# A change to a kernel

A Trainium2 kernel in raw Bass. Each change is traced through the code before it is run; then its result is given, and at the end why.

## The inputs

From the reference program:

~~~python
kernel_name = 'mk_gnn_preln_d4_gnn_r16_3ef119'
~~~

The reference program's inputs, by name, type and shape:

~~~text
x: float32 [6250, 128]
src: int32 [100000]
dst: int32 [100000]
edge_attr_32: float32 [100000, 32]
edge_attr_32_n2: float32 [100000, 32]
edge_attr_64: float32 [100000, 64]
edge_attr_64_n2: float32 [100000, 64]
edge_type_16: int32 [100000]
edge_weight: float32 [100000]
L0_gnn_eps: float32 [1]
L1_gnn_W_node: float32 [128, 128]
L1_gnn_b_node: float32 [128]
L1_gnn_conv_weight: float32 [3, 128, 128]
L1_gnn_w_ih: float32 [384, 128]
L1_gnn_w_hh: float32 [384, 128]
L1_gnn_b_ih: float32 [384]
L1_gnn_b_hh: float32 [384]
L2_gnn_weight: float32 [8, 128, 128]
L2_gnn_comp: float32 [16, 8]
L2_gnn_attn_w1: float32 [320, 128]
L2_gnn_attn_b1: float32 [128]
L2_gnn_attn_w2: float32 [128, 1]
L2_gnn_attn_b2: float32 [1]
L2_gnn_update: float32 [128, 128]
L3_gnn_W: float32 [128, 128]
L3_gnn_b: float32 [128]
~~~

## The kernel

This version passes the check below. Parts that the changes do not touch are left out, as marked.

~~~python
from contextlib import ExitStack, nullcontext
import concourse.bass as bass
from concourse import mybir
ALU = mybir.AluOpType
ACT = mybir.ActivationFunctionType
AX = mybir.AxisListType
F32 = mybir.dt.float32
BF16 = mybir.dt.bfloat16
I32 = mybir.dt.int32
U32 = mybir.dt.uint32
P = 128
D = 128
N = 6250
E = 100000
GN = 4
NG = -(-N // (P * GN))
NT = NG * GN
NP = NT * P
BLK = -(-N // P)
PAD_NODE = BLK * P - 1
R, B = 16, 8
LAYERS = 3
DE, DA = 64, 32
NN_FULL = N // P
N_REST = N - NN_FULL * P
BANK = 512
LN_EPS = 1e-5
TB = 112
NB = 7
# ... lines 30 to 33 left out
S = ET + BLK - 1
RD = 32
# ... lines 36 to 42 left out
EW_P, EW_C = 125, 16
EW_N = E // EW_P
EW_CHUNKS = EW_N // EW_C
PB = 8
PLACES = ET // PB
QB = 16
CH = 4
KC = P // CH
HB = BLK + 1
# ... lines 52 to 66 left out
XT, XC = 3 * GN, 4
LN0, N0, G0, G1, G2, N2, N3 = range(7)
# ... lines 69 to 72 left out
def gnn_kernel(nc, a, out):
# ... lines 74 to 76 left out
    with ExitStack() as ctx:
        def sb(name, shape, dt=F32):
            return ctx.enter_context(nc.sbuf_tensor(name, shape, dt))
        def sem(name):
            return ctx.enter_context(nc.semaphore(name))
# ... lines 82 to 90 left out
        ps = ctx.enter_context(nc.psum_tensor("ps", [P, 8, BANK], F32))
# ... lines 92 to 98 left out
        before = sb("before", [P, P])
# ... lines 100 to 109 left out
        X = sb("X", [P, NT, D])
        HNA = sb("HNA", [P, NT, W1])
        HN = HNA[:, :, 0:D]
        HTA = sb("HTA", [P, NT * W1])
        HT = HTA[:, 0:NP]
        acc3 = HTA[:, :].rearrange("p (t c) -> p t c", c=W1)
        HG = sb("HG", [P, GN, D])
# ... lines 117 to 122 stand in the diff
        nmean = sb("nmean", [P, NT])
        rstd = sb("rstd", [P, NT])
        nbias = sb("nbias", [P, NT])
        mhalf = sb("mhalf", [P, GN])
        inv_s = sb("inv_s", [P, NT])
        big = sb("big", [P, R * D])
        G = sb("G", [P, RD, W1])
        M = sb("M", [P, MR, P])
# ... lines 131 to 141 left out
        cmp = gate[:, :].bitcast(BF16).rearrange("p (b s) -> p b s", s=SW)
        T = HTA[:, 0:SC * 3 * P].rearrange("p (c x) -> p c x", c=SC)
        T_i = T.bitcast(I32)
        T_w = gate[:, 0:SC * P].rearrange("p (c x) -> p c x", c=SC)
        E_w = gate[:, BANK:BANK + SC * P].rearrange("p (c x) -> p c x", c=SC)
# ... lines 147 to 154 left out
        hs_row = gate[0:TB, 0:NB * P].rearrange("p (b c) -> p b c", b=NB)
        hs_i = hs_row.bitcast(I32)
        hs_eq = gate[0:TB, NB * P:NB * P + NB * P // 2].bitcast(BF16).rearrange("p (b c) -> p b c", b=NB)
# ... lines 158 to 173 left out
        chunks = sb("chunks", [P, NB, P])
        sorting = sb("sorting", [P, QB * BLK * 2 + PB * BLK + PB * BLK * 2])
        Qb = sorting[:, 0:2 * QB * BLK].rearrange("p (q c) -> p q c", q=2)
        pq = sorting[:, 2 * QB * BLK:(2 * QB + 2 * PB) * BLK].rearrange("p (q c) -> p q c", q=2)
        oh = sorting[:, (2 * QB + 2 * PB) * BLK:(2 * QB + 3 * PB) * BLK].bitcast(BF16) \
            .rearrange("p (q c) -> p q c", q=2)
# ... lines 180 to 186 stand in the diff
        hi_m = sorting[:, 0:2 * B4 * P].rearrange("p (q k c) -> p q k c", q=2, k=B4)
        lo_m = sorting[:, 2 * B4 * P:4 * B4 * P].rearrange("p (q k c) -> p q k c", q=2, k=B4)
        above = gate[:, ET:ET + KC * HB].rearrange("p (k h) -> p k h", k=KC)
        cix_f = sb("cix_f", [P, KC])
        rel3 = hs_t
        ix_d = ix_src
        b3_i = w_l[:, :].bitcast(I32)
        key3 = sb("key3", [T3_TB, T3_NB])
        under = gate[0:T3_TB, 0:T3_NB * (BLK - 1)].rearrange("p (t h) -> p t h", t=T3_NB)
        t_buf = [g_flat[:, q * R * D:(q + 1) * R * D] for q in range(2)]
        w_node = sb("w_node", [P, D])
        b_node = sb("b_node", [P, 1])
# ... lines 199 to 208 left out
        bb3 = gate[:, 0:S3]
        of_b3 = gate[0:BLK, S3:2 * S3]
        own3 = gate[:, S3:2 * S3]
        end3 = gate[:, 2 * S3:3 * S3]
        pk3 = gate[:, 2 * S3:3 * S3].bitcast(I32)
        low3 = gate[:, 3 * S3:4 * S3].bitcast(I32)
        low3_f = gate[:, 2 * S3:3 * S3]
# ... lines 216 to 223 left out
        w3T = sb("w3T", [P, D])
        b3 = sb("b3", [P, D])
# ... lines 226 to 236 left out
        by_rel = sorting[:, 0:RD * R].rearrange("p (s r) -> p s r", r=R)
# ... lines 238 to 282 left out
        s_g = [sem(f"s_g{u}") for u in range(RD)]
        s_mm = sem("s_mm")
        s_add = sem("s_add")
        s_hold = [sem(f"s_hold{k}") for k in range(3)]
        s_var = sem("s_var")
        s_rs = sem("s_rs")
# ... lines 289 to 294 stand in the diff
        s_a4 = sem("s_a4")
        s_a5 = sem("s_a5")
        s_a6 = sem("s_a6")
        s_a7 = sem("s_a7")
        s_a8 = sem("s_a8")
        s_a9 = sem("s_a9")
        s_a10 = sem("s_a10")
# ... lines 302 to 306 left out
        per = {
            "ln": (1, 1, 0, 0, 1, 1, 0),
            "a1": (0, 1, 1, 1, 1, 0, 1),
            "a3": (0, 1, 3, 3, 3, 1, 1),
            "a4": (0, 1, 3, 3, 3, 0, 0),
            "a5": (0, 1, 1, 1, 1, 0, 0),
            "a6": (0, 1, 1, 1, 0, 0, 1),
            "a7": (0, 0, 0, 0, 1, 1, 0),
            "a8": (0, 0, 2, 2, 2, 0, 1),
# ... lines 316 to 322 stand in the diff
        def stores(phase):
            return b("hst", phase)
        def unrolled(stages):
            deep = max(lag for lag, _ in stages)
            for s in range(NG + deep):
                for lag, step in stages:
                    if 0 <= s - lag < NG:
                        step(s - lag)
        def rounds(eng, r0, r1):
            return nullcontext(r0) if r1 == r0 + 1 else eng.Fori(r0, r1)
        def group(t, g):
# ... lines 334 to 339 stand in the diff
            for c in range(c0, c1):
                t = i * GN + c // 4
                if t < BLK:
                    yield t, c % 4
        PARTS = ((0, 4), (4, 10), (10, 16))
        N_LOADS = 26
        block = ctx.enter_context(nc.Block())
        rows_of = h_rows.rearrange("(t p) d -> p t d", p=P)
        @block.sync
        def _(sp):
            for s in (s_hst, *s_ts):
                sp.sem_inc(s, 16)
            sp.wait_ge(s_pad, 1)
            for k in range(XC - 1):
                at = slice(k * XT, (k + 1) * XT)
                sp.dma_start(X[:, at, :], a["x"][k * XT * P:(k + 1) * XT * P].rearrange("(t p) d -> p t d", p=P)) \
                    .then_inc(s_x[k], 16)
            at = (XC - 1) * XT
            sp.dma_start(X[:, at:NN_FULL, :], a["x"][at * P:NN_FULL * P].rearrange("(t p) d -> p t d", p=P)) \
                .then_inc(s_x[XC - 1], 16)
            sp.dma_start(X[0:N_REST, NN_FULL, :], a["x"][NN_FULL * P:N]).then_inc(s_x[XC - 1], 16)
            def load(dst, src):
                sp.dma_start(dst, src).then_inc(s_w, 16)
# ... lines 363 to 365 left out
            load(w_node[:], a["L1_gnn_W_node"])
            load(b_node[:], a["L1_gnn_b_node"].rearrange("(p c) -> p c", c=1))
# ... lines 368 to 377 left out
            load(b3[:], row(a["L3_gnn_b"], P))
# ... lines 379 to 387 left out
            sp.dma_start(ew_flat[E:EP].rearrange("(p c) -> p c", p=11), zf[0:11, 0:32]).then_inc(s_ews, 16)
            sp.dma_start(by_src[0:ASIDE].rearrange("c k -> (c k)").rearrange("(p k c) -> p k c", p=P, c=T3_TB),
                         zf[:, 0:T3_TB].rearrange("p (k c) -> p k c", k=1).broadcast_to((P, T3_NB, T3_TB))) \
                .then_inc(s_zd, 16)
            with sp.Fori(0, NG) as i:
                sp.wait_ge(s_hg, b("ln", LN0) + i + 1)
                sp.dma_start(rows_of[:, bass.ds(i * GN, GN), :], group(HN, i)).then_inc(s_hst, 16)
            sp.wait_ge(s_tabc, 16 * 12)
            sp.wait_ge(s_list, 1)
            for k in range(2):
                sp.dma_start(rows_i[:, k], tab_i[:, k * P:(k + 1) * P].rearrange("(b p) c -> p b c", p=TB)) \
# ... lines 399 to 401 left out
            def ew_load(c, q):
                at = bass.ds(c * EW_C, EW_C)
                sp.dma_start(za[:, q, 0, :, :], z_dram[:, at, :]).then_inc(s_ewl[q], 16)
                sp.dma_start(za[:, q, 1, :, :], e_dram[:, at, :]).then_inc(s_ewl[q], 16)
            for q in range(2):
                ew_load(q, q)
            with sp.Fori(0, EW_CHUNKS // 2 - 1) as i:
                for q in range(2):
                    sp.wait_ge(s_ewc, 2 * i + q + 1)
                    ew_load(2 * i + 2 + q, q)
            sp.wait_ge(s_ewc, EW_CHUNKS)
            sp.dma_start(ew_flat[0:E].rearrange("(p c) -> p c", p=EW_P), ew_t).then_inc(s_ews, 16)
            def h_store(phase, src, ready, at):
# ... lines 415 to 421 stand in the diff
            q_of = q_flat.rearrange("(j c) -> j c", c=QB * BLK)
            def q_load(j, q):
                sp.dma_start(Qb[:, q, :], q_of[bass.ds(j, 1), :].broadcast_to((P, QB * BLK))) \
                    .then_inc(s_qld[q], 16)
            for q in range(2):
                q_load(q, q)
            for j in range(2, ET // QB):
                sp.wait_ge(s_pl, (j - 1) * (QB // PB))
                q_load(j, j % 2)
            for l in range(LAYERS - 1):
                h_store(G0 + l, lambda i: HS[:], s_a6, b("a6", G0 + l))
            t_out = t_rows.rearrange("(t p r) d -> p t (r d)", p=P, r=R)
            def table_out(h):
                def step(i):
                    for t in range(i * GN + 2 * h, min(BLK, i * GN + 2 * h + 2)):
                        for e in range(2):
                            sp.wait_ge(s_te[e], 1 + 2 * (t + 1))
                        sp.dma_start(t_out[:, t, :], t_buf[t % 2]).then_inc(s_ts[t % 2], 16)
                return step
            def rows_out(i):
                sp.wait_ge(s_hg, b("ln", G2) + i + 1)
                sp.dma_start(rows_of[:, i * GN:(i + 1) * GN, :], HG[:]).then_inc(s_hst, 16)
# ... lines 444 to 455 stand in the diff
                pool.sem_inc(s, 1)
            nc.gpsimd.iota(irow[:], [[1, P]], base=0, channel_multiplier=0,
                           allow_small_or_imprecise_dtypes=True)
            nc.gpsimd.iota(icol[:], [[0, 1]], base=0, channel_multiplier=1,
                           allow_small_or_imprecise_dtypes=True)
            nc.gpsimd.iota(tcol[:], [[TB, NB]], base=0, channel_multiplier=1,
# ... lines 462 to 472 left out
            def gather(to, table, ix):
                return nc.gpsimd.indirect_dma_start(to, None, table, bass.IndirectOffsetOnAxis(ap=ix, axis=0))
# ... lines 475 to 479 left out
            def deviation(phase, i):
                at = slice(i * GN, (i + 1) * GN)
                pool.wait_ge(s_var, b("ln", phase) + i + 1)
                nc.gpsimd.tensor_tensor(rstd[:, at], var_e[:, at], mhalf[:], ALU.pow).then_inc(s_rs, 1)
                pool.wait_ge(s_rs, b("ln", phase) + i + 1)
                nc.gpsimd.tensor_tensor(nbias[:, at], nmean[:, at], rstd[:, at], ALU.mult).then_inc(s_ln, 1)
            placed = [0]
            def scatter(n):
                for c in range(placed[0], min(CHUNKS, placed[0] + n)):
                    v, k = divmod(c, KC)
                    nc.gpsimd.indirect_dma_start(
                        by_src, bass.IndirectOffsetOnAxis(ap=cix[:, c:c + 1], axis=0),
# ... lines 492 to 495 left out
            for i in range(NG):
# ... lines 497 to 501 left out
            pool.wait_ge(s_hst, 16 * stores(N0))
            gather_pass(PASS_L0, 0, S, h_rows, ix_src)
            pool.wait_ge(s_ews, 32)
            pool.wait_ge(s_cnt, 1)
            for i in range(NG):
                deviation(N0, i)
                if i < SC:
# ... lines 509 to 515 stand in the diff
                    pool.wait_ge(s_zd, 16)
                    pool.wait_ge(s_cix, done)
                    pool.wait_ge(s_part, 2 + done)
                for i in range(NG):
                    if per["ln"][ph]:
                        deviation(ph, i)
                    scatter(SCT[ph])
            pool.wait_ge(s_hst, 16 * b("hst", N2))
# ... lines 524 to 537 left out
            for i in range(NG):
                deviation(N2, i)
            pool.wait_ge(s_list, 2)
            pool.wait_ge(s_hst, 16 * stores(N3))
            gather_pass(PASS_L3, 0, S3, h_rows, ix_d)
        @block.tensor
        def _(pe):
# ... lines 545 to 548 left out
            def mm(dst, lhsT, rhs, start=True, stop=True):
                return nc.tensor.matmul(dst, lhsT, rhs, start=start, stop=stop, skip_group_check=True)
            def one_round(k, r, n, extra=None, steps=RD):
                for u in range(steps):
# ... lines 553 to 559 left out
                    mm(ps[:, u % SLOTS, 0:n], M[:, u % MR, :], G[:, u, 0:n]).then_inc(s_mm, 1)
# ... lines 561 to 567 left out
            def staircase(k0, k1, tb, nb, steps):
                unit()
                for c in range(SC):
                    for t in range(nb):
                        mm(ps[:, k1, c:c + 1], cmp[0:tb, t, c * P:(c + 1) * P], ones_b[0:tb, 0:1],
                           start=t == 0, stop=t == nb - 1)
                for t in range(nb):
                    mm(two[:, k0, 0:BANK], ones_b[0:tb, :], cmp[0:tb, t, 0:BANK], start=t == 0, stop=t == nb - 1)
                    last = mm(two[:, k0, BANK:steps], ones_b[0:tb, :], cmp[0:tb, t, BANK:steps],
                              start=t == 0, stop=t == nb - 1)
                last.then_inc(s_tr, 1)
            def by_step(k, of):
                for c in range(SC):
                    last = nc.tensor.transpose(two[:, k, c * P:(c + 1) * P], of(c), ident[:])
                return last
            def by_edge(k, tiles):
                unit()
                for t in range(NB):
                    at = t * TB if t < 4 else BANK + (t - 4) * TB
                    last = nc.tensor.transpose(two[:, k, at:at + TB], tiles[:, t, :], ident[0:TB, 0:TB])
                last.then_inc(s_tr, 1)
            def turn(dst, src, done):
                for j in range(GN):
                    last = nc.tensor.transpose(ps[:, dst, j * P:(j + 1) * P], src(j), ident[:])
                last.then_inc(done, 1)
            def new_h(j):
                return dS[:, j * P:(j + 1) * P]
            for s in (s_a1, s_a3, s_a5, s_a9, s_pm):
# ... lines 596 to 598 left out
            for k in range(3):
                last = by_step(k, lambda c: T[:, c, k * P:(k + 1) * P])
# ... lines 601 to 609 left out
            nc.tensor.transpose(ps[:, 7, 0:D], l3_raw, ident[:]).then_inc(s_tr, 1)
            unit()
            for l in range(LAYERS):
                last = mm(ps[:, 4 + l, 0:3 * D], convT[:, l, :], ihT)
            last.then_inc(s_tr, 1)
            gather_pass(PASS_L0, SORT_AT, NRD, D)
# ... lines 616 to 631 stand in the diff
                last = mm(ps[0:BLK, 6, v:v + 1], cnt[:, 0:BLK, v], ones[0:TB, 0:1])
            last.then_inc(s_tr, 1)
            unit()
            for v in range(NB):
                to = ps[0:TB, 7, v * BLK:(v + 1) * BLK]
                mm(to, before[0:TB, 0:TB], cnt[:, 0:BLK, v], stop=False)
                mm(to, wide[:, 0, v, 0:TB], before4[:, 0:BLK], start=False)
            for v in range(NB):
                mm(ps[:, 6, v * HB:(v + 1) * HB], wide[:, 0, v, :], before[0:BLK, 0:HB])
                to = ps[:, 5, v * HB:(v + 1) * HB]
                mm(to, wide[:, 1, v, :], before[0:BLK, 0:HB], stop=False)
                mm(to, pre_w[:, v, :], ident[0:BLK, 0:HB], start=False)
            mm(ps[:, 4, 0:BLK], all_w, before[0:BLK, 0:BLK])
            mm(ps[0:BLK, 4, BLK:HB], before[0:BLK, 0:BLK], c_all[:]).then_inc(s_tr, 1)
            unit()
            by_step(1, lambda c: E_w[:, c, :]).then_inc(s_tr, 1)
            def place(r, u):
                v = u // PB
                j = (r - PLACE_AT) * (RD // PB) + v
                if u % PB == 3 and not (isinstance(j, int) and j >= PLACES):
                    pe.wait_ge(s_oh, j + 1)
                    mm(ps[:, 4 + v % 2, 0:PB * BLK], before_b[:], oh[:, v % 2, :]).then_inc(s_rk, 1)
            def order(i, rr, u):
# ... lines 655 to 658 left out
                if isinstance(i, int) and 2 * i + part >= NB:
# ... lines 660 to 666 left out
                ins = mm(ps[:, 6 + part, 0:P], hi_m[:, t // B4 % 2, t % B4, :], lo_m[:, t // B4 % 2, t % B4, :],
                         start=c == 0, stop=c == TB - 1)
                if t % B4 == B4 - 1:
                    ins.then_inc(s_pm, 1)
# ... lines 671 to 673 left out
            for l in range(LAYERS):
                pe.wait_ge(s_a10, b("a10", G0 + l))
# ... lines 676 to 680 left out
                elif k == PASS_L1 + 1:
                    with pe.Fori(0, 2) as i:
# ... lines 683 to 688 left out
                def gru_in(i):
                    pe.wait_ge(s_a2, b("a2", ph) + i)
                    turn(4, lambda j: HN[:, bass.ds(i * GN + j, 1), :].rearrange("p t d -> p (t d)"), s_a1)
                def gru_gates(i):
                    pe.wait_ge(s_a4, b("a4", ph) + 3 * i - 2)
# ... lines 694 to 697 left out
                    pe.wait_ge(s_a2, b("a2", ph) + i + 1)
                    mm(bank(0), wc[:, l, 0:D], aT, start=False).then_inc(s_a3, 1)
                    mm(bank(2), wc[:, l, 2 * D:3 * D], aT).then_inc(s_a3, 1)
                    pe.wait_ge(s_a4, b("a4", ph) + 3 * i - 1)
                    mm(bank(1), hhT[:, D:2 * D], feat(i), stop=False)
                    mm(bank(1), wc[:, l, D:2 * D], aT, start=False).then_inc(s_a3, 1)
                def gru_back(i):
                    pe.wait_ge(s_a8, b("a8", ph) + 2 * i + 2)
                    if l < LAYERS - 1:
                        pe.wait_ge(s_a6, b("a6", ph) + i)
                    else:
                        pe.wait_ge(s_a7, b("a7", G2) + i)
                        if i >= 3:
                            pe.wait_ge(s_a10, b("a10", G2) + i - 2)
                    turn(5, new_h, s_a5)
                def next_in(i):
                    pe.wait_ge(s_hg, b("ln", G2) + i + 1)
                    pe.wait_ge(s_a7, b("a7", G2) + min(NG, i + 3))
                    turn(5, lambda j: HG[:, j, :], s_a9)
                def table(part):
                    def step(i):
                        pe.wait_ge(s_a10, b("a10", G2) + i + 1)
                        for t, c in table_parts(i, *PARTS[part]):
                            pe.wait_ge(s_te[1 - c % 2], 1 + 2 * t + c // 2)
                            mm(bank(6 + c % 2), HT[:, t * P:(t + 1) * P], big[:, c * BANK:(c + 1) * BANK]) \
                                .then_inc(s_tm, 1)
                    return step
                if l < LAYERS - 1:
                    unrolled([(0, gru_in), (0, gru_gates), (1, gru_back)])
                else:
                    unrolled([(1, gru_back), (0, gru_in), (4, table(0)), (0, gru_gates), (4, table(1)),
                              (3, next_in), (4, table(2))])
            unit()
            for c, w in ((0, D), (1, D), (2, 2 * DA)):
                last = nc.tensor.transpose(ps[0:w, 4, c * R:(c + 1) * R], erps[:, c * D:c * D + w],
                                           ident[0:R, 0:R])
            last.then_inc(s_tr, 1)
            unit()
            for c, w in ((0, D), (1, D), (2, 2 * DA)):
                last = mm(ps[0:R, 5, 0:D], erT[0:w, c, :], aw1[0:w, c, :], start=c == 0, stop=c == 2)
            last.then_inc(s_tr, 1)
            unit()
            mm(ps[:, 4, 64:64 + R], ones[0:R, :], adiag[:]).then_inc(s_tr, 1)
# ... lines 741 to 743 left out
            for k in range(2):
                mm(two[:, 2 + k, 0:BANK], bounds_w[:, k, :], of_b3[:, 0:BANK])
                last = mm(two[:, 2 + k, BANK:S3], bounds_w[:, k, :], of_b3[:, BANK:S3])
            last.then_inc(s_tr, 1)
# ... lines 748 to 752 left out
            def n2_mm(i):
                pe.wait_ge(s_a7, b("a7", N2) + i)
                for j in range(GN):
                    last = mm(ps[:, 0, j * D:(j + 1) * D], HT[:, bass.ds((i * GN + j) * P, P)], upd[:])
                last.then_inc(s_a3, 1)
            unrolled([(0, n2_mm)])
            pe.wait_ge(s_a7, b("a7", N3))
            gather_pass(PASS_L3, 0, FULL3, W1)
            one_round(PASS_L3, FULL3, W1, steps=S3 - FULL3 * RD)
# ... lines 762 to 774 stand in the diff
        def _(dve):
            V = nc.vector
            class Chain:
                def __init__(self, s):
                    self.s, self.base, self.k, self.at = s, 0, 0, 0
                def __call__(self, ins):
                    self.k += 1
                    ins.then_inc(self.s, 1)
                    dve.wait_ge(self.s, self.at + self.base + self.k)
                def turn(self, i, steps):
                    self.k, self.at = 0, i * steps
                def leave(self, turns, steps):
                    assert self.k == steps
                    self.base, self.k, self.at = self.base + turns * steps, 0, 0
                def part(self, turns, steps, rest):
                    assert self.k == rest
                    self.base, self.k, self.at = self.base + turns * steps + rest, 0, 0
            link, first, norm, last = Chain(s_v), Chain(s_v0), Chain(s_v1), Chain(s_v2)
# ... lines 793 to 797 left out
            def ready(ins):
                ins.then_inc(s_rdy, 1)
# ... lines 800 to 802 left out
            for s in (s_var, s_a6, s_a7, s_a8, s_te[1]):
# ... lines 804 to 809 left out
            V.memset(X[:, NN_FULL:NT, :], 0.0).then_inc(s_pad, 1)
# ... lines 811 to 819 left out
            def steps_of(key, tb, nb, steps, k0, k1, to_b, to_bb):
                for t in range(nb):
                    ins = V.tensor_scalar(cmp[0:tb, t, :], srow[0:tb, :], key[0:tb, t:t + 1], None, ALU.is_gt)
                ready(ins)
                unit_done()
                V.tensor_scalar(tix[:], ps[:, k1, 0:SC], float(tb * nb - 1), None, ALU.min).then_inc(s_tix, 1)
                link(V.scalar_tensor_tensor(to_bb, two[:, k0, 0:steps], -1.0, srow[:, 0:steps], ALU.mult, ALU.add))
# ... lines 827 to 830 left out
            link(V.tensor_tensor(key_f[0:TB, :], key_f[0:TB, :], tcol[0:TB, :], ALU.add))
            steps_of(key_f, TB, NB, S, 0, 4, b_i[:], bb)
            def norm_step(ph, i):
                norm.turn(i, 2)
                dve.sem_inc(s_hold[1], 1)
                for j in range(GN):
                    ins = V.bn_stats(bst[:, j, :], X[:, bass.ds(i * GN + j, 1), :].rearrange("p t d -> p (t d)"))
                norm(ins)
                dve.sem_inc(s_hold[1], 1)
                for j in range(GN):
                    ins = V.bn_aggr(mv[:, j, :], bst[:, j, :])
                norm(ins)
                V.tensor_scalar(var_e[:, bass.ds(i * GN, GN)], mv[:, :, 1], LN_EPS, None, ALU.add)
                V.tensor_scalar(nmean[:, bass.ds(i * GN, GN)], mv[:, :, 0], -1.0, None, ALU.mult) \
                    .then_inc(s_var, 1)
            def xg(i):
                return group(X, i).rearrange("p j d -> p (j d)")
# ... lines 848 to 867 left out
            with dve.Fori(0, NG) as i:
                dve.wait_ge(s_hg, b("ln", LN0) + i + 1)
                V.scalar_tensor_tensor(xg3(i), group(HN, i), eps1[:], xg3(i), ALU.mult, ALU.add).then_inc(s_init, 1)
            dve.wait_ge(s_init, NG)
            def build(k, slot, s, of, weight):
                at = of[:, bass.ds(s, 1)]
                if weight is None:
                    ins = V.tensor_scalar(M[:, slot, :], irow[:], at, None, ALU.is_equal)
                else:
                    ins = V.tensor_scalar(M[:, slot, :], irow[:], at, weight[:, bass.ds(s, 1)],
                                          ALU.is_equal, ALU.mult)
                ins.then_inc(s_m, 1)
# ... lines 880 to 882 left out
            def one_round(k, r, ahead, acc, n, of, weight, blocks, extra=None, steps=RD):
# ... lines 884 to 887 left out
                for u in range(steps):
# ... lines 889 to 893 left out
                    to = acc[:, bass.ds(at_b[u], 1), 0:n].rearrange("p t d -> p (t d)")
                    V.tensor_tensor(to, to, ps[:, u % SLOTS, 0:n], ALU.add).then_inc(s_add, 1)
# ... lines 896 to 902 left out
            def ew_chunk(c, q, turn):
                dve.wait_ge(s_ewl[q], 32 * (turn + 1))
                link(V.tensor_tensor(za[:, q, 0, :, :], za[:, q, 0, :, :], za[:, q, 1, :, :], ALU.mult))
                link(V.tensor_reduce(ew_r[:], za[:, q, 0, :, :], AX.X, ALU.add))
                V.tensor_copy(ew_t[:, bass.ds(c * EW_C, EW_C)], ew_r[:]).then_inc(s_ewc, 1)
            def weigh_and_count(r, u):
                i = r - SORT_AT
                if u == 0:
                    link.turn(i, 6)
                if u % 16 == 7:
                    ew_chunk(i * 2 + u // 16, u // 16, i)
                if u % 16 == 13:
                    h = i * 2 + u // 16
                    link(V.tensor_scalar(hs_eq, hs_row, srow[0:TB, bass.ds(h, 1)], None, ALU.is_equal))
                    V.tensor_reduce(cnt[:, bass.ds(h, 1), :].rearrange("p h b -> p (h b)"), hs_eq, AX.X, ALU.add)
            lead_in(PASS_L0, rel, w_l)
            gather_pass(PASS_L0, 0, SORT_AT, X, D, rel, w_l, b_i)
            def from_pair(to, k):
                V.tensor_copy(to[:, 0:4 * TB], two[:, k, 0:4 * TB])
                return V.tensor_copy(to[:, 4 * TB:ET], two[:, k, BANK:BANK + ET - 4 * TB])
# ... lines 923 to 927 left out
            ready(V.scalar_tensor_tensor(rows[:, 0], rows[:, 0], 2.0 * P, rows[:, 1], ALU.mult, ALU.add))
# ... lines 929 to 939 left out
            ready(V.tensor_copy(w3T[:], ps[:, 7, 0:D]))
            unit_done()
            V.tensor_copy(wc[:], ps[:, 4:4 + LAYERS, 0:3 * D])
            V.tensor_tensor(b_rz[:], b_ih[:, 0:2], b_hh[:, 0:2], ALU.add)
            V.tensor_copy(eix_u[:], eix[:]).then_inc(s_eix, 1)
            link.leave(1, link.k)
            gather_pass(PASS_L0, SORT_AT, NRD, X, D, rel, w_l, b_i, weigh_and_count)
            link.leave(NRD - SORT_AT, 6)
            signal(s_cnt)
# ... lines 949 to 961 stand in the diff
            signal(s_rdy)
            unit_done()
            link(V.tensor_scalar(c_i[:], ps[0:BLK, 6, 0:NB], CH - 1.0, None, ALU.add))
            link(V.tensor_single_scalar(c_i[:], c_i[:], 2, ALU.logical_shift_right))
            link(V.tensor_copy(c_f[:], c_i[:]))
            V.tensor_reduce(c_all[:], c_f[:], AX.X, ALU.add)
            link(V.memset(c_pre[:, 0:1], 0.0))
            for v in range(1, NB):
                link(V.tensor_tensor(c_pre[:, v:v + 1], c_pre[:, v - 1:v], c_f[:, v - 1:v], ALU.add))
            link(V.tensor_scalar(c_rest[:], c_f[:], -1.0, c_all[:], ALU.mult, ALU.add))
            V.tensor_copy(wide[:, 0], lanes(c_f[:], BLK, P))
            V.tensor_copy(wide[:, 1], lanes(c_rest[:], BLK, P))
            V.tensor_copy(pre_w, lanes(c_pre[:], BLK, P))
# ... lines 975 to 981 left out
            V.tensor_tensor(bounds[:, 1:2], c_all[:], ps[0:BLK, 4, BLK:HB], ALU.add)
# ... lines 983 to 991 left out
            def relation(r, u):
                if r < R and u % 4 == 0:
                    at = big[:, r * D:(r + 1) * D]
                    m = u // 4
                    c = comp_b[:, r * B + m:r * B + m + 1]
                    if m == 0:
                        link(V.tensor_scalar(at, basis[:, m, :], c, None, ALU.mult))
                    else:
                        link(V.scalar_tensor_tensor(at, basis[:, m, :], c, at, ALU.mult, ALU.add))
            def one_hots(j, v):
                hs = hs_t[:, bass.ds(j * PB, PB)].rearrange("p (k c) -> p k c", c=1).broadcast_to((P, PB, BLK))
                of = srow[:, 0:BLK].rearrange("p (k c) -> p k c", k=1).broadcast_to((P, PB, BLK))
                to = oh[:, v % 2, :].rearrange("p (k c) -> p k c", k=PB)
                V.tensor_tensor(to, of, hs, ALU.is_equal).then_inc(s_oh, 1)
            def place(r, u):
# ... lines 1007 to 1009 left out
                if u == 0:
                    link.turn(i, 8)
                if isinstance(j, int) and j >= PLACES:
# ... lines 1013 to 1015 left out
                if u % PB == 6:
                    q, half = v // 2, v % 2
                    at = pq[:, half, :]
                    dve.wait_ge(s_rk, j + 1)
                    dve.wait_ge(s_qld[q], 16 * (i + 1))
                    V.tensor_tensor(at, ps[:, 4 + half, 0:PB * BLK],
                                    Qb[:, q, half * PB * BLK:(half + 1) * PB * BLK], ALU.add).then_inc(s_pl, 1)
# ... lines 1023 to 1025 left out
                    V.tensor_copy(pos[:, bass.ds(j * PB, PB)], pos_f[:]).then_inc(s_pos, 1)
            def places(j, q):
                at = bass.ds(j * B4, B4)
                row = irow[:].rearrange("p (k c) -> p k c", k=1).broadcast_to((P, B4, P))
                for t, to, done in ((hi_f, hi_m, s_hi), (lo_f, lo_m, s_lo)):
                    V.tensor_tensor(to[:, q], row, lanes(t[:, at], P, P), ALU.is_equal).then_inc(done, 1)
            def chunk_places(v):
# ... lines 1033 to 1037 left out
                V.tensor_tensor(cix[:, bass.ds(v * KC, KC)], cix_f[:], ccol[:], ALU.add).then_inc(s_cix, 1)
# ... lines 1039 to 1048 left out
            for l in range(LAYERS):
# ... lines 1050 to 1061 left out
                dve.wait_ge(s_zero, 1 + NG * l)
# ... lines 1063 to 1076 left out
                def gru_n(i):
                    first.turn(i, 3)
                    dve.wait_ge(s_a3, b("a3", ph) + 3 * i + 2)
                    dve.wait_ge(s_a4, b("a4", ph) + 3 * i + 1)
                    first(V.scalar_tensor_tensor(tS, bank(3), b_hh[:, 2:3], rS, ALU.add, ALU.mult))
                    V.tensor_tensor(tS, tS, bank(2), ALU.add).then_inc(s_a8, 1)
                def gru_h(i):
                    dve.wait_ge(s_a4, b("a4", ph) + 3 * i + 3)
                    dve.wait_ge(s_a5, b("a5", ph) + i)
                    if l < LAYERS - 1:
                        dve.wait_ge(s_a10, b("a10", ph) + i)
                    first(V.tensor_tensor(dS, feat(i), nS, ALU.subtract))
                    first(V.tensor_tensor(dS, dS, zS, ALU.mult))
                    V.tensor_tensor(dS, dS, nS, ALU.add).then_inc(s_a8, 1)
                def gru_x(i):
                    dve.wait_ge(s_a5, b("a5", ph) + i + 1)
# ... lines 1093 to 1096 left out
                def table_even(part):
                    def step(i):
                        for t, c in table_parts(i, *PARTS[part]):
                            if c % 2 == 0:
                                dve.wait_ge(s_tm, 4 * t + c + 1)
                                dve.wait_ge(s_ts[t % 2], 16 * (1 + t // 2))
                                V.tensor_copy(t_buf[t % 2][:, c * BANK:(c + 1) * BANK], bank(6)).then_inc(s_te[1], 1)
# ... lines 1104 to 1127 left out
            def attention(r):
                at = bass.ds(r * RD, RD)
# ... lines 1130 to 1133 left out
                V.tensor_reduce(a_l[:, at], by_rel, AX.X, ALU.add).then_inc(s_aw, 1)
# ... lines 1135 to 1146 left out
            dve.wait_ge(s_zero, 1 + NG * LAYERS)
# ... lines 1148 to 1153 left out
            link(V.tensor_reduce(key3[:], under, AX.X, ALU.add))
            link(V.tensor_tensor(key3[:], key3[:], tcol3[:], ALU.add))
# ... lines 1156 to 1160 left out
            link(V.scalar_tensor_tensor(bb3, bb3, -1.0, srow[:, 0:S3], ALU.mult, ALU.add))
            V.scalar_tensor_tensor(end3, bb3, -float(P), two[:, 3, 0:S3], ALU.mult, ALU.add)
            link(V.scalar_tensor_tensor(own3, bb3, -float(P), two[:, 2, 0:S3], ALU.mult, ALU.add))
# ... lines 1164 to 1182 left out
            def n2_x(i):
                first.turn(i, 2)
                dve.wait_ge(s_a3, b("a3", N2) + i + 1)
                for j in range(GN):
                    at = bass.ds(i * GN + j, 1)
                    ins = V.scalar_tensor_tensor(tS[:, j * D:(j + 1) * D], ps[:, 0, j * D:(j + 1) * D],
                                                 HNA[:, at, D:W1].rearrange("p t d -> p (t d)"),
                                                 HNA[:, at, 0:D].rearrange("p t d -> p (t d)"), ALU.mult, ALU.add)
                first(ins)
                V.sem_inc(s_a7, 1)
                first(V.scalar_tensor_tensor(xg(i), tS, 0.0, xg(i), ALU.max, ALU.add))
                norm_step(N2, i)
            unrolled([(0, n2_x)])
            first.leave(NG, 2)
            norm.leave(NG, 2)
            lead_in(PASS_L3, rel3, None)
            dve.wait_ge(s_zero, 1 + NG * (LAYERS + 1))
            with dve.Fori(0, FULL3) as r:
                one_round(PASS_L3, r, RD, acc3, W1, rel3, None, b3_i)
            one_round(PASS_L3, FULL3, 0, acc3, W1, rel3, None, b3_i, steps=S3 - FULL3 * RD)
            dve.wait_ge(s_add, SLOTS + PASS_L3 * S + S3)
# ... lines 1204 to 1225 stand in the diff
            def hold(s, value):
                act.wait_ge(s, value)
                act.sem_inc(s_hold[2], 1)
            for s in (s_hg, s_a2, s_a4, s_a10, s_te[0]):
                act.sem_inc(s, 1)
            act.sem_inc(s_part, 2)
# ... lines 1232 to 1238 left out
            def tile_table(to, name):
                act.dma_start(to[0:FULL, :], a[name][0:FULL * P].rearrange("(t c) -> t c", c=P)).then_inc(s_tabc, 16)
                act.dma_start(to[FULL:FULL + 1, 0:REST],
# ... lines 1242 to 1250 left out
            def normalise(ph, dst, free=None):
                def step(i):
                    hold(s_ln, b("ln", ph) + i + 1)
                    if free:
                        free(i)
                    for j in range(GN):
                        ins = A.activation(dst(i, j), X[:, bass.ds(i * GN + j, 1), :].rearrange("p t d -> p (t d)"),
                                           ACT.Relu, bias=nbias[:, bass.ds(i * GN + j, 1)],
                                           scale=rstd[:, bass.ds(i * GN + j, 1)])
                    ins.then_inc(s_hg, 1)
                return step
            def into_hn(i, j):
                return HN[:, bass.ds(i * GN + j, 1), :].rearrange("p t d -> p (t d)")
            def into_hg(i, j):
                return HG[:, j, :]
            unrolled([(0, normalise(LN0, into_hn))])
            act.wait_ge(s_init, NG)
            act.wait_ge(s_hst, 16 * stores(N0))
            zeros = zf[:, 0:1].rearrange("p (t c) -> p t c", t=1)
            A.copy(HNA[:], zeros.broadcast_to((P, NT, W1))).then_inc(s_zero, 1)
            def copy_in(ph):
# ... lines 1272 to 1279 stand in the diff
                    if ph in (G0, G1, G2):
# ... lines 1281 to 1293 stand in the diff
                    act.wait_ge(s_lo, j + 1)
                    q = (part * (TB // B4) + c) % 2
                    for k in range(B4):
                        to = lo_m[:, q, k, :]
                        ins = A.mul(to, to, pk[:, bass.ds(j * B4 + k, 1)])
                    ins.then_inc(s_low, 1)
                v = i * 2 + part
                act.wait_ge(s_pm, 1 + (v + 1) * (TB // B4))
                A.copy(chunks[:, bass.ds(v, 1), :].rearrange("p v c -> p (v c)"), ps[:, 6 + part, 0:P]) \
                    .then_inc(s_part, 1)
            for l in range(LAYERS):
                ph = G0 + l
                if PASS_L1 + l == PASS_L1 + 1:
                    with act.Fori(0, 2) as i:
# ... lines 1308 to 1312 left out
                def gates_rz(i):
                    act.wait_ge(s_a3, b("a3", ph) + 3 * i + 1)
                    if not (isinstance(i, int) and i == 0):
                        act.wait_ge(s_a8, b("a8", ph) + 2 * i)
                    A.activation(rS, bank(0), ACT.Sigmoid, bias=b_rz[:, 0:1]).then_inc(s_a4, 1)
                    act.wait_ge(s_a3, b("a3", ph) + 3 * i + 3)
                    A.activation(zS, bank(1), ACT.Sigmoid, bias=b_rz[:, 1:2]).then_inc(s_a4, 1)
                def gate_n(i):
                    act.wait_ge(s_a8, b("a8", ph) + 2 * i + 1)
                    A.activation(nS, tS, ACT.Tanh, bias=b_ih[:, 2:3]).then_inc(s_a4, 1)
                def keep(i):
                    hold(s_a8, b("a8", ph) + 2 * i + 2)
                    A.copy(feat(i), dS).then_inc(s_a10, 1)
                def hg_used(i):
                    if not (isinstance(i, int) and i == 0):
                        act.wait_ge(s_a9, b("a9", G2) + i)
                    act.wait_ge(s_hst, 16 * (stores(G2) + i))
                def next_copy(i):
                    hold(s_a9, b("a9", G2) + i + 1)
                    A.copy(feat(i), bank(5)).then_inc(s_a10, 1)
                def table_odd(part):
                    def step(i):
                        for t, c in table_parts(i, *PARTS[part]):
                            if c % 2 == 1:
                                act.wait_ge(s_tm, 4 * t + c + 1)
                                act.wait_ge(s_ts[t % 2], 16 * (1 + t // 2))
                                A.copy(t_buf[t % 2][:, c * BANK:(c + 1) * BANK], bank(7)).then_inc(s_te[0], 1)
                    return step
                if l < LAYERS - 1:
                    unrolled([(0, copy_in(ph)), (1, keep), (0, gates_rz), (0, gate_n)])
                else:
                    unrolled([(0, copy_in(ph)), (4, table_odd(0)), (0, gates_rz), (4, table_odd(1)), (0, gate_n),
                              (2, normalise(G2, into_hg, hg_used)), (3, next_copy), (4, table_odd(2))])
            act.wait_ge(s_att, 1)
            A.activation(alog[:, 1:2], alog[:, 0:1], ACT.Sigmoid, bias=ab2[:]).then_inc(s_att, 1)
            with act.Fori(0, NRD) as r:
                act.wait_ge(s_aw, r + 1)
                for u in range(RD):
                    act.wait_ge(s_g[u], 16 * (PASS_L2 * NRD + r + 1))
                    A.mul(G[:, u, 0:D], G[:, u, 0:D], a_l[:, bass.ds(r * RD + u, 1)]).then_inc(s_gs, 1)
            def clean3(i):
                lo, hi = i * GN * W1, (i + 1) * GN * W1
                act.wait_ge(s_a3, b("a3", N2) + min(NG, i + 2))
                A.copy(HTA[:, lo:hi], zf[:, 0:1].broadcast_to((P, hi - lo))).then_inc(s_zero, 1)
# ... lines 1357 to 1378 left out
~~~

## The check

Each version is built for the chip and then run in the instruction-level simulator with its race detector on. The run must end, and the outputs must be finite and agree with the reference within bounds. A version can fail by a data race, a semaphore race, a deadlock, NaN or inf, wrong values, a read of memory that it has not written, or a refusal by the build. The simulator fills memory that was never written with NaN and refuses most reads of bytes that still belong to an earlier tile.

## Change 1, to the kernel above

~~~diff
--- before.py
+++ after.py
@@ -117,6 +117,9 @@
         HS = sb("HS", [P, GN, D])
         gate = sb("gate", [P, T3_NB * SW // 2])
         aT, rS, zS, nS, tS, dS = [gate[:, k * BANK:(k + 1) * BANK] for k in range(6)]
+        aT2 = [aT, gate[:, 6 * BANK:7 * BANK]]
+        HG2 = [HG, gate[:, 3 * BANK:4 * BANK].rearrange("p (j d) -> p j d", j=GN)]
+        HS2 = [HS, gate[:, 4 * BANK:5 * BANK].rearrange("p (j d) -> p j d", j=GN)]
         bst = sb("bst", [P, GN, 6])
         mv = sb("mv", [P, GN, 2])
         var_e = sb("var_e", [P, NT])
@@ -180,7 +183,7 @@
         pos_f = sb("pos_f", [P, PB])
         wide = big[0:BLK, 0:2 * NB * P].rearrange("s (k b c) -> s k b c", k=2, b=NB)
         all_w = big[0:BLK, 2 * NB * P:2 * NB * P + P]
-        pre_w = gate[0:BLK, 3 * BANK:3 * BANK + NB * P].rearrange("s (b c) -> s b c", b=NB)
+        pre_w = sorting[0:BLK, 0:NB * P].rearrange("s (b c) -> s b c", b=NB)
         hi_f = gate[:, 0:ET]
         lo_i = gate[:, ET:2 * ET].bitcast(I32)
         lo_f = hs_t[:, 0:ET]
@@ -289,6 +292,7 @@
         s_ln = sem("s_ln")
         s_hg = sem("s_hg")
         s_hst = sem("s_hst")
+        s_hs = [sem("s_hs0"), sem("s_hs1")]
         s_a1 = sem("s_a1")
         s_a2 = sem("s_a2")
         s_a3 = sem("s_a3")
@@ -316,7 +320,7 @@
             "a2": (0, 1, 1, 1, 1, 0, 1),
             "a10": (0, 1, 1, 1, 1, 0, 0),
             "a9": (0, 0, 0, 0, 1, 0, 0),
-            "hst": (1, 1, 1, 1, 1, 1, 1),
+            "hst": (1, 0, 1, 1, 1, 1, 0),
         }
         def b(name, phase):
             return 1 + NG * sum(per[name][:phase])
@@ -334,6 +338,7 @@
             return t[:, bass.ds(g * GN, GN), :]
         def feat(g):
             return HT[:, bass.ds(g * GN * P, GN * P)]
+        N0_STORES = ((NG + 1) // 2, NG // 2)
         def bank(k, n=GN * P):
             return ps[:, k, 0:n]
         def table_parts(i, c0, c1):
@@ -415,7 +420,9 @@
                 with sp.Fori(0, NG) as i:
                     sp.wait_ge(ready, i + at + 1)
                     sp.dma_start(rows_of[:, bass.ds(i * GN, GN), :], src(i)).then_inc(s_hst, 16)
-            h_store(N0, lambda i: HS[:], s_a6, b("a6", N0))
+            for i in range(NG):
+                sp.wait_ge(s_a6, b("a6", N0) + i + 1)
+                sp.dma_start(rows_of[:, i * GN:(i + 1) * GN, :], HS2[i % 2][:, :, :]).then_inc(s_hs[i % 2], 16)
             sp.wait_ge(s_qrdy, 1)
             sp.dma_start(q_flat.rearrange("(b p h) -> p b h", p=TB, h=BLK), Q[:]).then_inc(s_qst, 16)
             sp.wait_ge(s_qst, 16)
@@ -444,12 +451,14 @@
             unrolled([(4, table_out(0)), (2, rows_out), (4, table_out(1))])
             h_store(N2, lambda i: group(HN, i), s_hg, b("ln", N2))
             out_of = out[0:NN_FULL * P].rearrange("(t p) d -> p t d", p=P)
-            with sp.Fori(0, NG - 1) as i:
+            for i in range(NG - 1):
                 sp.wait_ge(s_a6, b("a6", N3) + i + 1)
-                sp.dma_start(out_of[:, bass.ds(i * GN, GN), :], HS[:]).then_inc(s_hst, 16)
+                sp.dma_start(out_of[:, i * GN:(i + 1) * GN, :], HS2[i % 2][:, :, :]).then_inc(s_hs[i % 2], 16)
             sp.wait_ge(s_a6, b("a6", N3) + NG)
-            sp.dma_start(out[NN_FULL * P:N], HS[0:N_REST, NN_FULL - (NG - 1) * GN, :]).then_inc(s_hst, 16)
-            sp.wait_ge(s_hst, 16 * (stores(N3) + NG))
+            sp.dma_start(out[NN_FULL * P:N], HS2[(NG - 1) % 2][0:N_REST, NN_FULL - (NG - 1) * GN, :]) \
+                .then_inc(s_hs[(NG - 1) % 2], 16)
+            for q in range(2):
+                sp.wait_ge(s_hs[q], 16 * (N0_STORES[q] + (NG + 1 - q) // 2))
         @block.gpsimd
         def _(pool):
             for s in (s_rs, s_ln):
@@ -509,7 +518,11 @@
                     gather(E_w[:, i, :], ew_flat.rearrange("(t c) -> t c", c=P), tix[:, i:i + 1]).then_inc(s_tg[1], 16)
             for l in range(LAYERS):
                 ph = G0 + l
-                pool.wait_ge(s_hst, 16 * stores(ph))
+                if l == 0:
+                    for q in range(2):
+                        pool.wait_ge(s_hs[q], 16 * N0_STORES[q])
+                else:
+                    pool.wait_ge(s_hst, 16 * stores(ph))
                 gather_pass(PASS_L1 + l, 0, S, h_rows, ix_src)
                 if PASS_L1 + l in PASS_ORDER:
                     done = PASS_ORDER[PASS_L1 + l][1]
@@ -616,16 +629,19 @@
             added((PASS_L0 + 1) * S)
             def n0_in(i):
                 pe.wait_ge(s_hg, b("ln", N0) + i + 1)
-                pe.wait_ge(s_a2, b("a2", N0) + i)
-                turn(4, lambda j: HG[:, j, :], s_a1)
+                if i >= 2:
+                    pe.wait_ge(s_a2, b("a2", N0) + i - 1)
+                turn(4 + 2 * (i % 2), lambda j: HG2[i % 2][:, j, :], s_a1)
             def n0_mm(i):
                 pe.wait_ge(s_a2, b("a2", N0) + i + 1)
-                pe.wait_ge(s_a10, b("a10", N0) + i)
-                mm(bank(0), w_node[:], aT).then_inc(s_a3, 1)
+                if i >= 2:
+                    pe.wait_ge(s_a10, b("a10", N0) + i - 1)
+                mm(bank(i % 2), w_node[:], aT2[i % 2]).then_inc(s_a3, 1)
             def n0_back(i):
                 pe.wait_ge(s_a4, b("a4", N0) + i + 1)
-                pe.wait_ge(s_a6, b("a6", N0) + i)
-                turn(5, new_h, s_a5)
+                if i >= 2:
+                    pe.wait_ge(s_a6, b("a6", N0) + i - 1)
+                turn(5 + 2 * (i % 2), new_h, s_a5)
             unrolled([(0, n0_in), (1, n0_mm), (2, n0_back)])
             unit()
             for v in range(NB):
@@ -762,13 +778,15 @@
             added(PASS_L3 * S + S3)
             def n3_in(i):
                 pe.wait_ge(s_a8, b("a8", N3) + i + 1)
-                pe.wait_ge(s_a2, b("a2", N3) + i)
-                turn(4, lambda j: HG[:, j, :], s_a1)
+                if i >= 2:
+                    pe.wait_ge(s_a2, b("a2", N3) + i - 1)
+                turn(4 + 2 * (i % 2), lambda j: HG2[i % 2][:, j, :], s_a1)
             def n3_mm(i):
                 pe.wait_ge(s_a2, b("a2", N3) + i + 1)
-                pe.wait_ge(s_a6, b("a6", N3) + i)
+                if i >= 2:
+                    pe.wait_ge(s_a6, b("a6", N3) + i - 1)
                 for j in range(GN):
-                    last = mm(ps[:, 0, j * D:(j + 1) * D], aT[:, j * P:(j + 1) * P], w3T[:])
+                    last = mm(ps[:, i % 2, j * D:(j + 1) * D], aT2[i % 2][:, j * P:(j + 1) * P], w3T[:])
                 last.then_inc(s_a3, 1)
             unrolled([(0, n3_in), (1, n3_mm)])
         @block.vector
@@ -949,13 +967,18 @@
             dve.wait_ge(s_add, SLOTS + (PASS_L0 + 1) * S)
             def flat(t):
                 return t[:, :, :].rearrange("p j d -> p (j d)")
+            def n0_rows(i):
+                dve.wait_ge(s_a5, b("a5", N0) + i + 1)
+                if i >= 2:
+                    dve.wait_ge(s_hs[i % 2], 16 * (i // 2))
+                V.tensor_copy(flat(HS2[i % 2]), bank(5 + 2 * (i % 2))).then_inc(s_a6, 1)
             def rows_copy(ph):
                 def step(i):
                     dve.wait_ge(s_a5, b("a5", ph) + i + 1)
                     dve.wait_ge(s_hst, 16 * (stores(ph) + i))
                     V.tensor_copy(flat(HS), bank(5)).then_inc(s_a6, 1)
                 return step
-            unrolled([(0, lambda i: norm_step(N0, i)), (2, rows_copy(N0))])
+            unrolled([(0, lambda i: norm_step(N0, i)), (4, n0_rows)])
             norm.leave(NG, 2)
             def lanes(t, n, m):
                 return t.rearrange("s (b c) -> s b c", c=1).broadcast_to((n, t.shape[1], m))
@@ -1204,22 +1227,24 @@
             link(V.tensor_scalar(inv_s[:], acc3[:, :, D], 1.0, None, ALU.max))
             link(V.reciprocal(inv_s[:], inv_s[:]))
             def n3_y(i):
-                dve.wait_ge(s_a1, b("a1", N3) + i)
+                if i >= 2:
+                    dve.wait_ge(s_a1, b("a1", N3) + i - 1)
                 for j in range(GN):
                     at = bass.ds(i * GN + j, 1)
-                    ins = V.scalar_tensor_tensor(HG[:, j, :], acc3[:, at, 0:D].rearrange("p t d -> p (t d)"),
+                    ins = V.scalar_tensor_tensor(HG2[i % 2][:, j, :], acc3[:, at, 0:D].rearrange("p t d -> p (t d)"),
                                                  inv_s[:, at], HN[:, at, :].rearrange("p t d -> p (t d)"),
                                                  ALU.mult, ALU.add)
                 ins.then_inc(s_a8, 1)
             def n3_out(i):
                 first.turn(i, 1)
                 dve.wait_ge(s_a3, b("a3", N3) + i + 1)
-                dve.wait_ge(s_hst, 16 * (stores(N3) + i))
+                dve.wait_ge(s_hs[i % 2], 16 * (N0_STORES[i % 2] + i // 2))
+                to = HS2[i % 2]
                 for j in range(GN):
-                    ins = V.tensor_tensor(HS[:, j, :], ps[:, 0, j * D:(j + 1) * D], b3[:], ALU.add)
+                    ins = V.tensor_tensor(to[:, j, :], ps[:, i % 2, j * D:(j + 1) * D], b3[:], ALU.add)
                 first(ins)
-                V.tensor_tensor(flat(HS), flat(HS), xg(i), ALU.add).then_inc(s_a6, 1)
-            unrolled([(0, n3_y), (1, n3_out)])
+                V.tensor_tensor(flat(to), flat(to), xg(i), ALU.add).then_inc(s_a6, 1)
+            unrolled([(0, n3_y), (3, n3_out)])
         @block.scalar
         def _(act):
             A = nc.scalar
@@ -1272,8 +1297,10 @@
                 def step(i):
                     act.wait_ge(s_a1, b("a1", ph) + i + 1)
                     if ph in (N0, N3):
-                        if not (isinstance(i, int) and i == 0):
-                            act.wait_ge(s_a3, b("a3", ph) + i)
+                        if i >= 2:
+                            act.wait_ge(s_a3, b("a3", ph) + i - 1)
+                        A.copy(aT2[i % 2], bank(4 + 2 * (i % 2))).then_inc(s_a2, 1)
+                        return
                     elif not (isinstance(i, int) and i == 0):
                         act.wait_ge(s_a3, b("a3", ph) + 3 * i)
                     A.copy(aT, bank(4)).then_inc(s_a2, 1)
@@ -1281,13 +1308,16 @@
                         A.copy(group(HNA, i), zeros.broadcast_to((P, GN, W1))).then_inc(s_zero, 1)
                 return step
             def hg_free(i):
-                act.wait_ge(s_a1, b("a1", N0) + i)
+                if i >= 2:
+                    act.wait_ge(s_a1, b("a1", N0) + i - 1)
+            def into_hg2(i, j):
+                return HG2[i % 2][:, j, :]
             def n0_relu(i):
                 act.wait_ge(s_a5, b("a5", N0) + i)
                 hold(s_a3, b("a3", N0) + i + 1)
-                A.activation(dS, bank(0), ACT.Relu, bias=b_node[:]).then_inc(s_a4, 1)
-                A.activation(feat(i), bank(0), ACT.Relu, bias=b_node[:]).then_inc(s_a10, 1)
-            unrolled([(0, normalise(N0, into_hg, hg_free)), (0, copy_in(N0)), (1, n0_relu)])
+                A.activation(dS, bank(i % 2), ACT.Relu, bias=b_node[:]).then_inc(s_a4, 1)
+                A.activation(feat(i), bank(i % 2), ACT.Relu, bias=b_node[:]).then_inc(s_a10, 1)
+            unrolled([(0, normalise(N0, into_hg2, hg_free)), (1, copy_in(N0)), (2, n0_relu)])
             def order(i, part):
                 for c in range(TB // B4):
                     j = (i * 2 + part) * (TB // B4) + c
~~~

### Trace

1. Diff walk.
- `aT2`, `HG2`, `HS2`: second buffers in `gate` at columns 3072..3583, 1536..2047 (nS) and 2048..2559 (tS).
- `pre_w`: from `gate` to `sorting[0:BLK, 0:896]`.
- `s_hs`: two new DMA semaphores. `per["hst"]` is zero at N0 and N3. `N0_STORES` is new.
- SP: N0 and N3 stores alternate `HS2` and `s_hs`, with a new final wait.
- Pool: layer 0 waits on `s_hs`.
- PE: N0 uses banks 4/6, 0/1 and 5/7. N3 uses 4/6 and 0/1.
- DVE: `n0_rows` at lag 4, `n3_y` and `n3_out` double buffered, the latter at lag 3.
- ACT: `copy_in`, `hg_free`, `into_hg2` and `n0_relu` by parity, at new lags.

2. Constants. BLK=49, NG=13, NT=52, NN_FULL=48, N_REST=106, so `N0_STORES=(7,6)`. Is `gate` wide enough for column 3583? Its width is T3_NB*SW//2, defined in left-out lines. The T3 shape can only be guessed: the scatters send by_src NB*KC=224 groups of 128 chunks of 4, which is 896 tiles, perhaps 112 by 8. That gives S3=896+48=944, and `low3 = gate[:, 3 * S3:4 * S3]` ends at 3776. The new view ends at 3584, inside it.

3. Store counts. N0: even i gives 7 stores, odd gives 6. `n0_rows(2)` waits `s_hs[0]>=16` (store 0), `n0_rows(3)` waits `s_hs[1]>=16` (store 1), and `n0_rows(12)` waits 96 (stores 0..10, even). N3: `n3_out(0)` waits 112, `n3_out(1)` 96, `n3_out(12)` 16*(7+6)=208. The final waits are 16*(7+7)=224 and 16*(6+6)=192. SP issues 0..11 in the loop and 12 separately on queue 0, totals 14 and 12. They agree. The DMA page warns that two DMAs sharing a semaphore can fill each other's counts. Store i+2 is issued only after `s_a6` of i+2, which follows a full wait on store i, so one is in flight per semaphore.

4. `s_hst` bases. stores(N0)=1+13=14, for the initial increment and LN0. stores(G0)=14, stores(G1)=27, b("hst",N2)=53, stores(N3)=66. Each matches the stores still issued on it. G0's `rows_copy(0)` waits only 16*14, which no longer proves N0 store 12 has left HS. Does something else? Pool waits both `s_hs` totals before `gather_pass(PASS_L1...)`, the rounds' matmuls need those gathers, and DVE adds follow the matmuls, all before G0. That chain closes HS and `h_rows`.

5. N0 cycle check. ACT slot s runs normalise(s), copy_in(s-1), relu(s-2). PE runs in(s), mm(s-1), back(s-2). DVE runs norm_step(s), n0_rows(s-4). Trip s=2: normalise(2) waits for turn 0, already issued at PE s=0. copy_in(1) waits turn 1, at PE s=1. relu(0) waits mm(0), at PE s=1. Trip s=4: back(2) needs `s_a6` of rows(0), which DVE reaches after norm_step(4), and norm_step waits on nothing downstream. Middle trip s=8: back(6) needs rows(4), at DVE s=8, which needs back(4) from PE s=6 and store 2. Last: back(12) at s=14 needs rows(10), also DVE s=14. No cycle.

6. N0 buffer reuse. mm(i) writes bank i%2 after `s_a10` shows relu(i-2), whose second read carries the increment. turn(i) writes bank 4 or 6 after copy_in(i-2). back(i) writes 5 or 7 after rows(i-2). `aT2` is rewritten after mm(i-2), `HG2` after turn(i-2). dS is still single: relu(i) waits `s_a5 >= b+i`, so back(i-1) has read it. After N0, does a PE write to bank 6 or 7 meet a reader? Bank 6's last reader is copy_in(11), covered by mm(12)'s wait for copy 12 on the FIFO ACT queue. Bank 7 is written in the second unit, after DVE's later results; the body of `unit` is left out, but its printed pairing is with `s_rdy`.

7. Aliases during N0. `E_w` is `gate` 512..1407 and is gathered by Pool then; HG2[1] begins at 1536. `hs_eq` ends at 1344. `cmp` reads of the staircases ended before DVE used their results, and ACT's first write follows `s_ln`, hence DVE. No overlap.

8. `pre_w` in `sorting` overlaps Qb columns 0..1567. Could q_load overwrite it before PE reads it? q_load follows `s_qst`, which follows `s_qrdy`. Q comes from the PSUM bank 7 matmuls, in the same unit as the `pre_w` matmuls, whose increment is on the unit's last matmul. PE completes in order, so DVE cannot produce Q earlier. The write by DVE precedes that unit, so the bytes exist.

9. HS2[1] after N0. Store 11 reads `gate` 2048..2559, and `n0_rows` waits only for store 9 on queue 1. `above` is `gate` 784..2383, overlapping 2048..2383, and DVE writes it for `chunk_places`. Is that write after the Pool chain of step 4? The calls and the body of `chunk_places` are in left-out lines. If they come after a round of PASS_L1, the gathers order them; if before it, nothing printed does. `pre_w` had the same overlap and was moved. This cannot be settled from the print.

10. N3. n3_y(i) waits for turn(i-2), and in(i) waits y(i) and copy(i-2). mm(2) at PE s=3 waits `s_a6` of out(0), at DVE s=3 after y(3), which needs only turn(1) from PE s=1. At s=4, y(4) needs turn(2), issued before. Last: mm(12) at s=13 needs out(10), at DVE s=13. No cycle. Bank i%2 is rewritten only after out(i-2), whose add is waited through `first`. HS2[1] is tS, last used by DVE in N2, and `aT2[1]` is written after DVE signals y.

11. Operands. TensorE reads SBUF and writes PSUM in spans of 512 fp32, one bank each. DVE copies and adds take one PSUM input. The `i >= 2` tests get Python integers from `unrolled`; the N3 call of `copy_in` is left out. The partial store uses HS2[0][0:106, 0], since 48-48=0.

12. Weighing. Counts, parities and lags all close. The riskiest access is the DMA read of HS2[1] by store 11 against later writers of `gate`; its closing line would be Pool's `pool.wait_ge(s_hs[q], 16 * N0_STORES[q])` through the PASS_L1 gathers, provided `above` is written after them. A data race there is the leading alternative. The forecast is that the version passes, with moderate confidence.

Verdict before the run: it passes the check (chance of passing: 60 in 100).

### Result

The version passed the check. It also gave the right result on a Trainium2 chip.

## Why change 1 passed

A near version failed with a data race:

~~~text
RaceCondition: Single-core race (core 0)
WRITE(gate) without proper synchronization with prior op READ(gate) that updates s_hs1 to 96, but this WRITE only waited on s_hs1 >= 80. The prior op is SDMA packets on HWDGE queue of SP (qSPDynamicHW) engines 0,1,2,3,4,5,6,7,8,9,10,11,12,13,14,15 (#160 on engine 0).
Prior Instruction I-178 :  SP DMACopy wait:S[s_a6]>=13 out=[dt.float32@h_rows_set+720896:[[128, 128], [16384, 4], [1, 128]]] in=[dt.float32@gate_set+2048:[[3584, 128], [128, 4], [1, 128]]] queue=qSPDynamicHW mode=Copy oob_is_err=True cce_op=AluOpType.bypass single_packet=False ant_dge_precooked=True  update:S[s_hs1]+=16
[cut]
~~~

From that version to this one:

~~~diff
--- before.py
+++ after.py
@@ -184,5 +184,5 @@
         wide = big[0:BLK, 0:2 * NB * P].rearrange("s (k b c) -> s k b c", k=2, b=NB)
         all_w = big[0:BLK, 2 * NB * P:2 * NB * P + P]
-        pre_w = gate[0:BLK, 3 * BANK:3 * BANK + NB * P].rearrange("s (b c) -> s b c", b=NB)
+        pre_w = sorting[0:BLK, 0:NB * P].rearrange("s (b c) -> s b c", b=NB)
         hi_f = gate[:, 0:ET]
         lo_i = gate[:, ET:2 * ET].bitcast(I32)
~~~

The weak point is store 11 of N0. SP sends `HS2[i % 2]` to `h_rows`, and for odd i that view is `gate[:, 4 * BANK:5 * BANK]`, columns 2048 to 2559. DVE's last wait on `s_hs[1]` in N0 is `dve.wait_ge(s_hs[i % 2], 16 * (i // 2))` at i = 11, which is 80. Store 11 itself brings the semaphore to 96.

Soon afterwards DVE writes `pre_w`. In the near version that view was columns 1536 to 2431 of `gate`, rows 0 to 48, so it crossed the store's source in 2048 to 2431. The message fits: the prior read is `gate_set+2048`, issued on `s_a6` >= 13, updating `s_hs1` to 96, against a write that waited only for 80. It does not print the writer. `V.tensor_copy(pre_w, ...)` is the likely one, because the single differing line moves `pre_w`.

Here `pre_w = sorting[0:BLK, 0:NB * P]` keeps that write out of `gate`. Its new place overlaps `Qb`, among other views, and SP loads `Qb` only after `s_qrdy` and `s_qst`. Later PASS_L1 work is covered by Pool's wait for `16 * N0_STORES[q]`, 112 and 96. The rule comes from the message: a DVE write over a store's source needs a wait that shows the store's read complete; a wait reaching the count that the read posts does so, and 80 falls short of 96. The DMA page agrees that only the full count shows completion.

The trace in hindsight. The forecast was right. Steps 8 and 9 decided it: they cleared the new place of `pre_w` and saw that its old place overlapped store 11's source.

Step 2 is false in "That gives S3=896+48=944" and "ends at 3776". The message prints a row of 3584 elements for `gate`, so `low3`, ending at 4*S3, requires S3 of at most 896. `aT2[1]` ends at exactly 3584 and leaves no spare column.

Step 9 left `above`, columns 784 to 2383, open because the calls of `chunk_places` are left out. The clean run shows that the checker found no unordered write there; the calls that place it after Pool's wait are not printed. Step 8 rested partly on the left-out lines that form Q, and step 6 on the unprinted body of `unit`.

To carry over. When a DMA source is double buffered inside a shared scratch tensor, check every later write through another view of those columns against the wait for the last store of each parity, since the loop's own waits stop one store short.
